# A change to a kernel

A Trainium2 kernel in raw Bass. Each change is traced through the code before it is run; then its result is given, and at the end why.

## The kernel

This version passes the check below. Parts that the changes do not touch are left out, as marked.

~~~python
import concourse.bass as bass
from concourse import mybir
from concourse.alu_op_type import AluOpType as ALU
from contextlib import ExitStack
F32 = mybir.dt.float32
BF16 = mybir.dt.bfloat16
I32 = mybir.dt.int32
ACT = mybir.ActivationFunctionType
AX = mybir.AxisListType
P = 128
KEY_BIAS = 0x10000000
FIELD = 0x1FFF
# ... lines 13 to 56 left out
PLANS = {"first": sort_plan(FIRST_W, True), "second": sort_plan(SECOND_W, True), "route": sort_plan(ROUTE_W, False)}
WIDTHS = {"first": FIRST_W, "second": SECOND_W, "route": ROUTE_W}
TURNS = {net: [s for s in PLANS[net][0] if s[0] == "turn"] for net in PLANS}
def gnn_ffn_kernel(nc, x, src, dst, gnn_W, gnn_b, W_gat, att_src, att_dst, b_gat, ln_gamma, ln_beta,
# ... lines 61 to 64 left out
    EXP, _, HID = W1.shape
    HEADS = att_src.shape[0]
    FEAT = HEADS * EXP
    ROW = FEAT + 2 * HEADS
    DX = D + ROW
    WX = DX + ROW
    NX = DX + 6
    KC = D // P
    FC = HID // P
    NB = -(-N // P)
    NBP = NB + 1
    TAIL = N - (NB - 1) * P
    CHUNKS = 2
    RAW_W = (500, 1101)
    MORE = 64
    C_E = (P * RAW_W[0], P * 1024 + MORE * (RAW_W[1] - 1024))
    C_COUNTED = (C_E[0], P * RAW_W[1])
    C_W = (FIRST_W, SECOND_W)
    assert sum(C_E) == E1
    WIN = 2
# ... lines 85 to 90 left out
    C_WINS = [-(-e // G) for e in C_E]
    C_STEPS = [w + NB - 1 for w in C_WINS]
    WIN_FROM, STEP_FROM = (0, C_WINS[0]), (0, C_STEPS[0])
    WINS, STEPS = sum(C_WINS), sum(C_STEPS)
    halves = lambda n: [(0, n)] if n <= 300 else [(0, n // 2), (n // 2, n)]
    STEP_PARTS = [halves(n) for n in C_STEPS]
# ... lines 97 to 101 left out
    HQ = 10
    DIGITS_FROM, DIGITS_END = 64, 24
    ROUTE_MARKS = 98
    MARKS = NB
    GG = EXP - 1
    CHT = 4
    NCH = NB // CHT
    REST = NB - NCH * CHT
    GW = -(-(E2 + P * MARKS) // (P * GG * NCH))
    HCOLS = E2_W
    TG = (E2 + P * MARKS) // P
    LAST_W = TG - GW * (GG * NCH - 1)
# ... lines 114 to 119 stand in the diff
    ctx = ExitStack()
    with ctx:
        dram = lambda n, s, d=F32: nc.dram_tensor(n, s, d, kind="Internal").ap()
        brow_d = dram("brow_d", (3, WX), BF16)
        keys2_d = dram("keys2_d", (P * ROUTE_W,), I32)
        h_d = dram("h_d", (NBP * P, DX))
        xT_d = dram("xT_d", (P, NBP, KC * P))
        tab_d = dram("tab_d", (P * NBP, ROW))
        y_d = dram("y_d", (NB * P, EXP, D))
        sums_d = dram("sums_d", (P * TG, ROW))
        def sb(name, shape, dt=F32):
            return ctx.enter_context(nc.sbuf_tensor(name, shape, dt))
        def sem(name):
            return ctx.enter_context(nc.semaphore(name))
        BLOCKS = {net: -(-WIDTHS[net] // P) for net in WIDTHS}
        T_W = {net: BLOCKS[net] * P for net in WIDTHS}
        SORT_AREA = max(2 * T_W["route"] + 2 * E2_W + FIRST_W * 2 + 2 * RAW_W[1] + C_STEPS[1] + 2 * HCOLS + STEPS, 11460)
        big = sb("big", [P, NBP * NX + SORT_AREA])
        nodes = big[:, 0:NBP * NX]
        nodes3 = nodes.rearrange("p (n c) -> p n c", c=NX)
        node_stats = nodes3[:, :, DX:NX]
        o = NBP * NX
# ... lines 142 to 148 left out
        edge_rows = big[:, raw_at:raw_at + 2 * FIRST_W + 2 * RAW_W[1]]
        ROWS_AT = (0, 2 * FIRST_W)
        rows_raw, cols_raw = [], []
        for c in range(CHUNKS):
            rows_raw.append(big[:, o:o + RAW_W[c]].bitcast(I32))
            cols_raw.append(big[:, o + (FIRST_W, RAW_W[1])[c]:o + (FIRST_W, RAW_W[1])[c] + RAW_W[c]].bitcast(I32))
            o += 2 * (FIRST_W, RAW_W[1])[c]
        tile_rows = [edge_rows[:, ROWS_AT[c]:ROWS_AT[c] + C_W[c]] for c in range(CHUNKS)]
        tile_cols = [edge_rows[:, ROWS_AT[c] + (FIRST_W, RAW_W[1])[c]:ROWS_AT[c] + (FIRST_W, RAW_W[1])[c] + C_W[c]].bitcast(I32)
                     for c in range(CHUNKS)]
        block_over = big[:, o:o + C_STEPS[1]]
        o += C_STEPS[1]
# ... lines 161 to 164 left out
        assert o <= NBP * NX + SORT_AREA
        area = [NBP * NX]
        def over(*shape):
            size = 1
            for d in shape:
# ... lines 170 to 172 left out
            if len(shape) == 1:
                return columns
            if len(shape) == 2:
                return columns.rearrange("p (a b) -> p a b", a=shape[0])
            return columns.rearrange("p (a b c) -> p a b c", a=shape[0], b=shape[1])
        edge_ring = over(GG, GW, ROW)
        head_row = over(ROW)
        gat_slot = over(GG, GW).bitcast(I32)
        b_first, b_in, b_reset = over(GW), over(GW), over(GW)
        e_blk = over(GW, HEADS)
        m_run = over(GW + 1, HEADS)
        expo = over(GW, 2 * HEADS)
        keep = over(GW, HEADS)
# ... lines 186 to 193 left out
        nsum = over(NB, ROW)
# ... lines 195 to 199 left out
        assert area[0] <= NBP * NX + SORT_AREA
        gathered = sb("gathered", [P, RING, WIN, DX])
        flat = gathered[:, :, :, :].rearrange("p r t c -> p (r t c)")
# ... lines 203 to 211 stand in the diff
        wraw = flat[:, 8 * D + 4 * DX:10 * D + 4 * DX].rearrange("p (k c) -> p k c", k=KC)
        wt = flat[:, 10 * D + 4 * DX:10 * D + 4 * DX + KC * WX].rearrange("p (k c) -> p k c", k=KC)
# ... lines 214 to 217 left out
        ident = sb("ident", [P, P])
        iota_c = sb("iota_c", [P, P])
# ... lines 220 to 222 left out
        bits = sb("bits", [P, 1], I32)
        sign = sb("sign", [P, 1])
# ... lines 225 to 232 stand in the diff
        ring_tab = late[32:33, 0:STEPS].bitcast(I32)
        node_tab = late[64:65, 0:STEPS].bitcast(I32)
# ... lines 235 to 237 left out
        assert 2 * STEPS + LAY_MAX <= CHT * KC * P + NBP * ROW
        xc = late[:, 0:CHT * KC * P].rearrange("p (n c) -> p n c", n=CHT)
        table = late[:, CHT * KC * P:].rearrange("p (n f) -> p n f", f=ROW)
# ... lines 241 to 247 left out
        IDX_W = GW * GG * NCH
        flags = sb("flags", [P, IDX_W + 2 * (TG + 1)])
        edge_idx = flags[:, 0:IDX_W].bitcast(I32)
# ... lines 251 to 256 stand in the diff
        brow = mid[0:1, 1216:1216 + 2 * WX].rearrange("p (a c) -> p a c", a=2)
        brow_parts = late[0:1, 0:3 * WX // 2].bitcast(BF16).rearrange("p (a c) -> p a c", a=3)
# ... lines 259 to 261 left out
        wg = sb("wg", [P, KC, ROW])
# ... lines 263 to 270 left out
        tails_t = step_iota[0:NS, 0:4 * P].rearrange("p (a c) -> p a c", a=4)
# ... lines 272 to 275 left out
        SPILL_PARTS = [(a, min(a + BANK_NODES, NB), at) for a, at in zip(range(0, NB, BANK_NODES), (6, 7, 0))]
        head_node = sb("head_node", [P, 2])
        head_i = sb("head_i", [P, 3], I32)
        ps = ctx.enter_context(nc.psum_tensor("ps", [P, 8 * 512], F32))
        bank = lambda b: ps[:, b * 512:(b + 1) * 512]
        h_banks = [ps[:, b * 512:(b + 2) * 512].rearrange("p (t c) -> p t c", t=2) for b in (2, 6)]
        ps_step = [bank(2 + j)[:, 0:DX] for j in range(PRING)]
# ... lines 283 to 288 stand in the diff
                S[name] = sem(name)
            return S[name]
        raw_in, w_in, w2_in = [s("raw_in0"), s("raw_in1")], s("w_in"), s("w2_in")
# ... lines 292 to 313 left out
        xn2_ready, xn2_turned, xT2_ready = s("xn2_ready"), s("xn2_turned"), s("xT2_ready")
        xT_stored = [s("xT_stored0"), s("xT_stored1")]
        wg_ready, wg_summed = s("wg_ready"), s("wg_summed")
# ... lines 317 to 322 stand in the diff
        head_in, block_steps, block_expo, block_exp, block_summed = (
            s("head_in"), s("block_steps"), s("block_expo"), s("block_exp"), s("block_summed"))
        block_stored = [s(f"block_stored{g}") for g in range(GG)]
# ... lines 326 to 353 left out
        UNITS = NBP // 2
# ... lines 355 to 368 left out
        stat_tiles = lambda gap: range(min(STAT_FIRST + STAT_TILES * gap, NBP), min(STAT_FIRST + STAT_TILES * (gap + 1), NBP))
        NORM_PARTS = X_PARTS
        VAR_GAP = {-(-(NORM_PARTS[m + 1] - STAT_FIRST) // STAT_TILES): m for m in (1, 2)}
        COST = {"low": 1.37, "high": 1.35, "flip": 0.5, "lay": 1.2, "tiles": 5.0, "keys": 4.0, "save": 0.3, "flags": 9.0}
        def place(entries, first, last):
            total = sum(COST.get(entry[0], 0.7) for _, entry in entries)
            where, at, spent = [], first, 0.0
            for net, entry in entries:
                at = max(at, first + int((last - first - 8) * spent / total))
# ... lines 378 to 401 left out
        for at, net, entry in SIDE:
# ... lines 403 to 412 left out
        def upper_halves(net, which):
# ... lines 414 to 416 left out
            rest = max(width - whole - d, 0)
# ... lines 418 to 433 left out
        def _(sp):
# ... lines 435 to 445 left out
            for q, a in enumerate((att_src, att_dst)):
                sp.dma_start(att[:, q, :], a.rearrange("(o h) e -> o (h e)", o=1).to_broadcast([P, FEAT])).then_inc(wg_in, 16)
# ... lines 448 to 451 left out
            for raw, edges in ((rows_raw[1], src), (cols_raw[1], dst)):
                split = C_E[0] + P * 1024
                sp.dma_start(raw[:, 0:1024], edges[C_E[0]:split].rearrange("(p t) -> p t", p=P)).then_inc(raw_in[1], 16)
                sp.dma_start(raw[0:MORE, 1024:RAW_W[1]], edges[split:E1].rearrange("(p t) -> p t", p=MORE)).then_inc(raw_in[1], 16)
# ... lines 456 to 458 left out
            for q, a in enumerate((b_gat, ln_gamma, ln_beta)):
                sp.dma_start(gpar[:, q, :], a.rearrange("(o f) -> o f", o=1).to_broadcast([P, FEAT])).then_inc(w2_in, 16)
# ... lines 461 to 478 left out
            def note_window(i, j):
                sp.wait_ge(rows_in[j], 32 * i + 32)
                sp.sem_inc(landed, 1)
            def free_window(w):
                steps = sp.value_load(free_tab[0:1, bass.ds(w, 1)], min_val=1, max_val=STEPS)
                sp.wait_ge(step_done, steps)
                sp.sem_inc(slot_free, 1)
# ... lines 486 to 509 left out
            sp.dma_start(tab_d.rearrange("(p n) f -> p n f", p=P), table[:, :, :]).then_inc(table_stored, 16)
            def store_xT(u, par):
                sp.wait_ge(xT2_ready, u + 1)
                sp.dma_start(xT_d[:, bass.ds(2 * u, 2), :], xT[:, par, :].rearrange("p (t c) -> p t c", t=2)).then_inc(xT_stored[par], 16)
# ... lines 514 to 519 left out
            def load_chunk(start, tiles):
                sp.dma_start(xc[:, 0:tiles, :], xT_d[:, bass.ds(start, tiles), :]).then_inc(xc_in, 16)
            def expert_outputs(i, start, tiles, next_start, blocks):
                for e in range(EXP):
                    if e == EXP - 1 and next_start is not None:
                        sp.wait_ge(up_done, (i + 1) * EXP * FC)
                        load_chunk(next_start, CHT)
                    sp.wait_ge(y_copied, EXP * i + e + 1)
                    sp.dma_start(y_d[bass.ds(start * P, tiles * P), e, :].rearrange("(n p) c -> p n c", p=P),
                                 yst[:, e % 2, 0:tiles, :]).then_inc(y_stored[e % 2], 16)
                    if blocks and e < GG:
                        k = (i - 1) * GG + e
                        width = LAST_W if next_start is None and e == GG - 1 else GW
                        sp.wait_ge(block_summed, k + 1)
                        sp.dma_start(sums_d.rearrange("(p t) f -> p t f", p=P)[:, bass.ds(k * GW, width), :],
                                     edge_ring[:, e, 0:width, :]).then_inc(block_stored[e], 16)
            load_chunk(NCH * CHT, REST)
            expert_outputs(0, NCH * CHT, REST, 0, False)
            with sp.Fori(1, NCH) as i:
                expert_outputs(i, (i - 1) * CHT, CHT, i * CHT, True)
            expert_outputs(NCH, (NCH - 1) * CHT, CHT, None, True)
            for e in range(2):
                sp.wait_ge(y_stored[e], 16 * (NCH + 1) * EXP // 2)
            def load_final(q, j):
                sp.dma_start(fin_slot[j].rearrange("p t e c -> p t (e c)"),
                             y_d[bass.ds(q * 2 * P, 2 * P), :, :].rearrange("(t p) e c -> p t (e c)", p=P)).then_inc(fin_in[j], 16)
# ... lines 546 to 560 left out
        def _(pool):
            nc.gpsimd.memset(nodes[:, (NB - 1) * NX:NBP * NX], 0.0).then_inc(consts, 1)
            nc.gpsimd.memset(ident[:, :], 0.0).then_inc(consts, 1)
            nc.gpsimd.memset(tri[:, :], 1.0).then_inc(consts, 1)
            pool.wait_ge(consts, 3)
            nc.gpsimd.affine_select(out=ident[:, :], in_=ident[:, :], compare_op=ALU.not_equal, fill=1.0, base=0,
                                    pattern=[[-1, P]], channel_multiplier=1).then_inc(consts, 1)
            nc.gpsimd.affine_select(out=tri[:, :], in_=tri[:, :], compare_op=ALU.is_ge, fill=0.0, base=0,
                                    pattern=[[1, P]], channel_multiplier=-1).then_inc(consts, 1)
            nc.gpsimd.memset(ones[:, :], 1.0).then_inc(consts, 1)
            nc.gpsimd.memset(zero_bf[:, :], 0.0).then_inc(consts, 1)
            nc.gpsimd.iota(iota_i[:, :], [[0, 1]], base=0, channel_multiplier=1).then_inc(consts, 1)
            nc.gpsimd.iota(iota_c[:, :], [[1, P]], base=0, channel_multiplier=0,
# ... lines 574 to 580 stand in the diff
                           allow_small_or_imprecise_dtypes=True).then_inc(consts, 1)
            nc.gpsimd.memset(ones_bf[:, :], 1.0).then_inc(consts, 1)
            def normalise(u):
# ... lines 584 to 606 left out
            for c in range(CHUNKS):
                pool.wait_ge(tiles_ready, c + 1)
                for w in range(C_WINS[c]):
# ... lines 610 to 612 left out
                    for t in range(WIN):
                        at = WIN * w + t
                        nc.gpsimd.indirect_dma_start(
                            gathered[:, n % RING, t, :], None, h_d[:, :],
                            bass.IndirectOffsetOnAxis(ap=tile_cols[c][:, at:at + 1], axis=0)).then_inc(rows_in[n % RING], 16)
            pool.wait_ge(table_stored, 16)
            pool.wait_ge(slot_ready, 1)
            nc.gpsimd.indirect_dma_start(
                head_row, None, tab_d[:, :], bass.IndirectOffsetOnAxis(ap=head_i[:, 0:1], axis=0)).then_inc(head_in, 16)
            def gather_block(i, g, width, first):
                pool.wait_ge(slot_ready, GG * i + g + 2)
                if not first:
                    pool.wait_ge(block_stored[g], 16 * i)
                pool.sem_inc(gathers_begun, 1)
                for q in range(width):
                    nc.gpsimd.indirect_dma_start(
# ... lines 629 to 640 stand in the diff
            for m in range(2):
                for n in range(NODE_PARTS[m], NODE_PARTS[m + 1]):
                    nc.gpsimd.indirect_dma_start(
                        nsum[:, n, :], None, sums_d[:, :],
                        bass.IndirectOffsetOnAxis(ap=end_idx[:, n:n + 1], axis=0)).then_inc(node_sums_in[m], 16)
        @block.scalar
        def _(act):
            turns_done = [0]
            def turn_copies(net, cur, way):
# ... lines 650 to 652 left out
                if net == "first":
                    nc.scalar.activation(to[:, 0:256], bank(0)[:, 0:256], ACT.Copy).then_inc(turn_copied, 1)
                    return
                nc.scalar.activation(to[:, 0:512], bank(0), ACT.Copy)
                act.wait_ge(turned, 2 * turns_done[0])
                nc.scalar.activation(to[:, 512:1024], bank(1), ACT.Copy)
                left = WIDTHS[net] - 1024
                if way == "F":
                    nc.scalar.activation(to[:, 1024:1024 + left], bank(7)[:, 0:left], ACT.Copy).then_inc(turn_copied, 1)
                else:
                    nc.scalar.activation(to[0:left, 1024:1152], bank(7)[0:left, 0:P], ACT.Copy).then_inc(turn_copied, 1)
            steps_seen = [0]
            def shade(net, turned_before, which):
# ... lines 666 to 670 left out
                for to, frm in upper_halves(net, which):
                    last = nc.scalar.activation(to, frm, ACT.Copy)
                last.then_inc(shaded, 1)
            def count_signs(q):
                c, b = divmod(q, NBP)
                if q == 0 or q == NBP:
# ... lines 677 to 680 left out
                nc.scalar.activation(junk[:, 0:RAW_W[c]], rows_raw[c], ACT.Sign, bias=thr[:, b:b + 1],
# ... lines 682 to 686 left out
            def copy_xT(u):
# ... lines 688 to 690 left out
                nc.scalar.activation(xT[:, u % 2, :], bank(4 + u % 2), ACT.Copy).then_inc(xT_ready, 1)
            def copy_h(u):
# ... lines 693 to 697 left out
                nc.scalar.activation(hst[:, par, :, :], h_banks[par][:, :, 0:DX], ACT.Copy).then_inc(h_copied, 1)
# ... lines 699 to 709 left out
            nc.scalar.activation(wt[:, :, DX:WX], wg[:, :, :], ACT.Copy).then_inc(wt_copied, 1)
# ... lines 711 to 736 left out
            def rows_of_step(k):
# ... lines 738 to 741 left out
                if starts_load(k):
                    n = load_count(k)
                    rows_at[:] = nc.values_load_multi_w_load_instructions(
                        row_tab[0:1, k:k + n], engines=(mybir.EngineType.Activation,), min_val=0, max_val=ROWS_AT[1] + C_W[1] - WIN,
                        skip_runtime_bounds_check_because="the table holds clamped columns")[1]
                nc.scalar.activation(step_rows[:, k % ROWS_RING, :], edge_rows[:, bass.ds(rows_at[k - load_start(k)], WIN)], ACT.Copy).then_inc(rows_ready, 1)
            def digit(q):
                if q >= HQ:
                    act.wait_ge(digit_done, q + 1 - HQ)
                nc.scalar.activation(oh_hi[:, q % HQ, :], digit_axis[:, 0:64], ACT.Sign, bias=dig_hi[:, q:q + 1])
                nc.scalar.activation(oh_lo[:, q % HQ, :], digit_axis[:, :], ACT.Sign, bias=dig_lo[:, q:q + 1]).then_inc(digit_ready, 1)
# ... lines 753 to 758 left out
            for k in range(STEPS):
# ... lines 760 to 770 left out
                if RING <= k < RING + NBP:
                    count_signs(NBP + k - RING)
            act.wait_ge(var_ready, 1)
            nc.scalar.activation(std[:, :], mv[:, :, 1], ACT.Sqrt).then_inc(std_ready, 1)
            def copy_xT2(u, par, first):
# ... lines 776 to 778 left out
                nc.scalar.activation(xT[:, par, :], bank(4 + par), ACT.Copy).then_inc(xT2_ready, 1)
            for par in range(2):
                copy_xT2(par, par, True)
            with act.Fori(1, UNITS // 2) as i:
# ... lines 783 to 789 stand in the diff
                        if not (first and e < 2):
# ... lines 791 to 796 stand in the diff
                    nc.scalar.activation(yst[:, e % 2, 0:tiles, :].rearrange("p n c -> p (n c)"),
                                         ps[:, 1024:1024 + tiles * D], ACT.Copy).then_inc(y_copied, 1)
                    if blocks and e < GG:
# ... lines 800 to 807 stand in the diff
                part = slice(NODE_PARTS[m], NODE_PARTS[m + 1])
                act.wait_ge(share_expo, m + 1)
                nc.scalar.activation(shares[:, :, part, :], shares[:, :, part, :], ACT.Exp).then_inc(share_exp, 1)
# ... lines 811 to 815 left out
                for k in (range(EARLY_TILES), range(EARLY_TILES, len(PE_TILES)))[m]:
                    if k >= DIAGS:
                        act.wait_ge(fin_mul, k - DIAGS + 1)
                    for e in range(EXP):
                        last = nc.scalar.activation(diags[:, k % DIAGS, e, :], ident[:, :], ACT.Copy, scale=gate[:, e, PE_TILES[k]:PE_TILES[k] + 1])
                    last.then_inc(diag_ready, 1)
        @block.tensor
        def _(pe):
            pe.wait_ge(consts, 4)
            pe.wait_ge(w_in, 48)
            for k in range(KC):
                for m in range(KC):
                    last = nc.tensor.transpose(bank(7)[:, (k * KC + m) * P:(k * KC + m + 1) * P],
                                               wraw[:, m, k * P:(k + 1) * P], ident[:, :])
# ... lines 830 to 832 left out
            for m in range(KC):
                last = nc.tensor.matmul(bank(6)[:, 0:ROW], ones[:, :], wg[:, m, :], start=(m == 0), stop=(m == KC - 1))
            last.then_inc(wg_summed, 1)
            pe.wait_ge(wg_ready, 2)
            for k in range(KC):
                for m in range(KC):
                    nc.tensor.matmul(bank(6)[:, k * ROW:(k + 1) * ROW], wraw[:, m, k * P:(k + 1) * P], wg[:, m, :],
                                     start=(m == 0), stop=(m == KC - 1))
            for m in range(KC):
                last = nc.tensor.matmul(bank(6)[0:1, KC * ROW:(KC + 1) * ROW], bcol[:, m:m + 1], wg[:, m, :], start=(m == 0), stop=(m == KC - 1))
            last.then_inc(wt_turned, 1)
            pe.wait_ge(wt_copied, 1)
            def turn_x(u, par, ready, turned_x, first, until):
# ... lines 846 to 848 left out
                for t in range(2 * KC):
                    last = nc.tensor.transpose(bank(4 + par)[:, t * P:(t + 1) * P], xn[:, par, t * P:(t + 1) * P], ident[:, :])
                last.then_inc(turned_x, 1)
            def multiply_h(u, par, first):
# ... lines 853 to 855 left out
                for t in range(2):
                    o = h_banks[par][:, t, 0:WX]
                    for k in range(KC):
                        at = (t * KC + k) * P
# ... lines 860 to 863 left out
            def turn(net, cur, way, lay=None):
# ... lines 865 to 869 left out
                width, blocks = WIDTHS[net], BLOCKS[net]
                order = [0, 1, 2, 3] if net == "first" else [0, 1, 2, 3, 8, 4, 5, 6, 7]
                first = 2 if net == "first" else 4
                for n, b in enumerate(order):
# ... lines 874 to 876 left out
                    rows = min(P, width - b * P)
# ... lines 878 to 883 left out
            def lay_steps(c, n):
# ... lines 885 to 892 left out
                if stage == 0:
                    pe.wait_ge(sums_ready, (c + 1) * NBP)
                    nc.tensor.matmul(tab[0:NB, 0:1], signsum[:, c, 0:NB], ones[:, 0:1], start=True, stop=True)
                    nc.tensor.matmul(tab[0:NB, 1:2], signsum[:, c, 1:NBP], ones[:, 0:1], start=True, stop=True).then_inc(count_done, 1)
# ... lines 897 to 919 left out
            def step(k):
# ... lines 921 to 928 left out
                for t in range(WIN):
                    last = nc.tensor.matmul(ps_step[k % PRING], onehot[:, k % RING, t, :], flat[:, bass.ds(slot + t * DX, DX)],
                                            start=(t == 0), stop=(t == WIN - 1))
                last.then_inc(step_done, 1)
            def digit(q):
                pe.wait_ge(digit_ready, q + 1)
                nc.tensor.matmul(ps_hist, oh_lo[:, q % HQ, :], oh_hi[:, q % HQ, :], start=False, stop=False).then_inc(digit_done, 1)
# ... lines 936 to 949 left out
            turn_x(1, 1, xn2_ready, xn2_turned, True, None)
            with pe.Fori(1, UNITS // 2) as i:
# ... lines 952 to 958 stand in the diff
                    for f in range(FC):
                        if not (first and e == 0 and f < 2):
                            pe.wait_ge(act_done, (i * EXP + e) * FC + f - 1)
                        for k in range(KC):
# ... lines 963 to 968 stand in the diff
                    for n in range(tiles):
                        y = ps[:, 1024 + n * D:1024 + (n + 1) * D]
                        for f in range(FC):
# ... lines 972 to 980 stand in the diff
            last.then_inc(tails_turned, 1)
            pe.wait_ge(runs_ready, 1)
            nc.tensor.transpose(bank(5)[:, 0:NS], run_s[:, 0:P], ident[0:NS, 0:NS])
            nc.tensor.transpose(bank(5)[:, NS:2 * NS], run_m[:, 0:P], ident[0:NS, 0:NS]).then_inc(runs_turned, 1)
            pe.wait_ge(spill_ready, 1)
            for a, b, at in SPILL_PARTS:
                last = nc.tensor.matmul(bank(at)[:, 0:(b - a) * NC], spill_lo, spill_hi[:, a:b, :].rearrange("p n f -> p (n f)"),
# ... lines 988 to 990 left out
            for k, n in enumerate(PE_TILES):
# ... lines 992 to 996 left out
                for e in range(EXP):
                    last = nc.tensor.matmul(bank(k % HELD)[:, 0:D], diags[:, k % DIAGS, e, :], fin_slot[q % FR][:, t, e, :],
# ... lines 999 to 1001 left out
        def _(dve):
            V = nc.vector
            n = [0]
            def done(ins):
                n[0] += 1
                ins.then_inc(vec, 1)
                dve.wait_ge(vec, n[0])
            turns_done, shades = [0], [0]
            def shaded_step(net, which):
# ... lines 1011 to 1015 left out
                for hi, thi in upper_halves(net, (kind, 1 - cur, d)):
                    at = frm[:, 0:T_W[net] if kind == "low" else width // (2 * d) * 2 * d]
                    if len(thi.shape) == 3:
                        whole = at.shape[1]
                        lo = at.rearrange("p (b s d) -> p b s d", s=2, d=d)[:, :, 0, :]
                        tlo = to[:, 0:whole].rearrange("p (b s d) -> p b s d", s=2, d=d)[:, :, 0, :]
                    else:
                        whole = at.shape[1]
                        lo, tlo = frm[:, whole:whole + thi.shape[1]], to[:, whole:whole + thi.shape[1]]
# ... lines 1025 to 1076 left out
            def turn_begin():
                dve.sem_inc(sort_ready, 1)
# ... lines 1079 to 1085 left out
            def layer_stats():
                dve.wait_ge(stats_in, C_STEPS[1] + 1)
# ... lines 1088 to 1091 left out
                dve.sem_inc(var_ready, 1)
# ... lines 1093 to 1098 left out
            V.memset(rows_raw[1][MORE:P, 1024:RAW_W[1]], 0x3FFF).then_inc(consts, 1)
# ... lines 1100 to 1118 left out
            def chunk_tiles(c):
                net = ("first", "second")[c]
                at = PLANS[net][1]
# ... lines 1122 to 1127 left out
                dve.sem_inc(tiles_ready, 1)
            def lay_steps(c, n):
# ... lines 1130 to 1137 left out
                if stage == 0:
# ... lines 1139 to 1148 left out
                    dve.sem_inc(steps_ready, 1)
                    done(V.tensor_scalar(split_all[0:NB, :], ones[0:NB, :], small[0:NB, 5:6], None, ALU.mult))
                elif stage == 1:
                    done(V.tensor_copy(small[0:NB, 4:5], tab[0:NB, 2:3]))
                    done(V.tensor_scalar(block_over[0:NB, 0:C_STEPS[c]], step_iota[0:NB, 0:C_STEPS[c]], small[0:NB, 4:5], None, ALU.is_ge))
                    dve.sem_inc(steps_ready, 1)
                elif stage == 2:
                    V.tensor_scalar(block_base[:, k], tab[:, 0:b - a], float(P), None, ALU.mult)
                    done(V.tensor_scalar(node_tab[:, k], tab[64:65, 0:b - a], float(NX), None, ALU.mult))
                    dve.sem_inc(steps_ready, 1)
                elif stage == 3:
# ... lines 1160 to 1170 left out
                    dve.sem_inc(steps_ready, 1)
                else:
# ... lines 1173 to 1178 left out
                    dve.sem_inc(steps_ready, 1)
                    if b == C_WINS[c]:
                        dve.sem_inc(tab_ready, 1)
# ... lines 1182 to 1224 left out
            for at, which in enumerate(FIRST_STEPS):
                if at == 16:
                    dve.wait_ge(x_in[0], 16)
                    done(tile_stats(range(STAT_FIRST)))
                    for b in range(STAT_FIRST):
                        last = V.bn_aggr(mv[:, b, :], stats[:, b, :])
                    done(last)
                    variances(0)
                if at == 20:
                    attention_weights()
                if at == 23:
                    centre_weights()
                if at == 24:
# ... lines 1238 to 1251 left out
            V.tensor_scalar(last_row[:, :], ones[:, :], ident[:, P - 1:P], None, ALU.mult)
            V.tensor_scalar_add(digit_axis[:, :], iota_c[:, :], 0.5).then_inc(digits_in, 1)
# ... lines 1254 to 1265 left out
            def route_flags():
# ... lines 1267 to 1271 left out
                V.tensor_copy(head_node[:, :], head_i[:, 1:3])
                V.tensor_scalar_min(head_i[:, 0:1], head_i[:, 0:1], N - 1)
                done(V.tensor_scalar_min(edge_idx[:, 0:TG], edge_idx[:, 0:TG], N - 1))
# ... lines 1275 to 1280 stand in the diff
                V.tensor_copy(inside[:, :], key2)
                done(V.tensor_scalar(starts[:, :], key2, -1.0, 1.0, ALU.mult, ALU.add))
            def spread(k):
# ... lines 1284 to 1286 left out
                V.scalar_tensor_tensor(out=onehot[:, k % RING, :, :], in0=ps_iota.unsqueeze(1).to_broadcast([P, WIN, P]),
                                       scalar=block_base[:, k:k + 1],
                                       in1=step_rows[:, k % ROWS_RING, :].unsqueeze(2).to_broadcast([P, WIN, P]),
                                       op0=ALU.add, op1=ALU.is_equal).then_inc(onehot_ready, 1)
            nodes_at, last_col = [None], [None]
            def block_stats(k):
                dve.wait_ge(step_added, k + 1)
                V.bn_stats(nodes[:, bass.ds(last_col[0] + DX, 6)], nodes[:, bass.ds(last_col[0], D)]).then_inc(stats_in, 1)
            def add_step(k):
# ... lines 1296 to 1298 left out
                if starts_load(k):
                    n = load_count(k)
                    nodes_at[:] = nc.values_load_multi_w_load_instructions(
                        node_tab[0:1, k:k + n], engines=(mybir.EngineType.DVE,), min_val=0, max_val=NB * NX,
                        skip_runtime_bounds_check_because="a step's block is one of the NBP blocks")[1]
# ... lines 1304 to 1306 left out
                V.tensor_tensor(nodes[:, bass.ds(col, DX)], nodes[:, bass.ds(col, DX)], ps_step[k % PRING], ALU.add).then_inc(step_added, 1)
                last_col[0] = col
            def over_features(a):
                return a.unsqueeze(2).to_broadcast([P, NBP, ROW])
            own = nodes3[:, :, D:DX]
            dve.wait_ge(h_copied, UNITS)
            done(V.tensor_copy(ps_iota, iota_c[:, :]))
            V.bn_stats(node_stats[:, NB, :], nodes3[:, NB, 0:D]).then_inc(stats_in, 1)
            done(V.tensor_tensor(own, own, over_features(std[:, :]), ALU.mult))
            for k in range(STEPS):
                for net, entry in DVE_AT[k]:
# ... lines 1318 to 1324 left out
                    elif kind == "tiles":
                        chunk_tiles(1)
                    elif kind == "keys":
# ... lines 1328 to 1332 left out
                        dve.sem_inc(sort_stepped, 1)
                    elif kind == "save":
                        dve.sem_inc(keys2_ready, 1)
                    elif kind == "flags":
                        route_flags()
                    elif kind == "flip":
                        sort_step(net, entry)
                        dve.sem_inc(sort_stepped, 1)
                    else:
                        shaded_step(net, entry)
                        if FOLLOWED[net, id(entry)]:
                            dve.sem_inc(sort_stepped, 1)
# ... lines 1345 to 1356 left out
            V.tensor_tensor(table[:, :, :], own, over_features(rstd[:, :]), ALU.mult).then_inc(table_ready, 1)
            dve.sem_inc(slot_ready, 1)
            for g in range(GG):
                V.tensor_copy(gat_slot[:, g, :], edge_idx[:, g * GW:(g + 1) * GW]).then_inc(slot_ready, 1)
# ... lines 1361 to 1366 left out
            def normalise(u, par, first):
                if not first:
                    dve.wait_ge(xn2_turned, u - 1)
                for t in range(2):
                    last = V.tensor_scalar(xn[:, par, t * D:(t + 1) * D], nodes[:, bass.ds((2 * u + t) * NX, D)],
                                           mv[:, bass.ds(2 * u + t, 1), 0:1].rearrange("p a b -> p (a b)"),
                                           rstd[:, bass.ds(2 * u + t, 1)], ALU.subtract, ALU.mult)
# ... lines 1374 to 1376 left out
            with dve.Fori(1, UNITS // 2) as i:
# ... lines 1378 to 1386 left out
            V.tensor_reduce(small[:, 0:1], starts[:, 0:TG], axis=AX.X, op=ALU.max)
            done(V.tensor_reduce(small[:, 1:2], starts[:, 1:TG + 1], axis=AX.X, op=ALU.max))
# ... lines 1389 to 1393 left out
            V.tensor_scalar(spill_lo, iota_c[:, :], head_node[:, 1:2], None, ALU.is_equal)
# ... lines 1395 to 1400 left out
            V.memset(run_s[:, 0:1], 0.0)
            dve.wait_ge(head_in, 16)
            done(V.tensor_copy(carry_dst, head_row[:, FEAT + HEADS:ROW]))
# ... lines 1404 to 1410 stand in the diff
                scores, exps, kept = e_blk[:, 0:width, :], expo[:, 0:width, :], keep[:, 0:width, :]
                waits = [0]
                def after(ins):
                    waits[0] += 1
# ... lines 1415 to 1421 stand in the diff
                V.tensor_scalar(reset, starts[:, bass.ds(k * GW, width)], NEG, None, ALU.mult)
                after(V.tensor_copy(going, inside[:, bass.ds(k * GW, width)]))
                after(V.tensor_tensor(rows[:, :, FEAT + HEADS:ROW], rows[:, :, FEAT + HEADS:ROW], over_heads(first), ALU.mult))
                for h in range(HEADS):
                    last = V.tensor_tensor_scan(scores[:, :, h], going, rows[:, :, FEAT + HEADS + h], carry_dst[:, h:h + 1], ALU.mult, ALU.add)
                after(last)
                after(V.tensor_copy(carry_dst, scores[:, width - 1, :]))
                after(V.tensor_tensor(scores, scores, rows[:, :, FEAT:FEAT + HEADS], ALU.add))
                after(V.scalar_tensor_tensor(out=scores, in0=scores, scalar=0.2, in1=scores, op0=ALU.mult, op1=ALU.max))
                for h in range(HEADS):
                    last = V.tensor_tensor_scan(m_run[:, 1:width + 1, h], reset, scores[:, :, h], m_run[:, 0, h:h + 1], ALU.add, ALU.max)
                after(last)
                V.tensor_tensor(exps[:, :, 0:HEADS], scores, m_run[:, 1:width + 1, :], ALU.subtract)
                V.tensor_tensor(exps[:, :, HEADS:2 * HEADS], m_run[:, 0:width, :], m_run[:, 1:width + 1, :], ALU.subtract).then_inc(block_expo, 1)
                dve.wait_ge(block_exp, k + 1)
                V.tensor_copy(rows[:, :, NS:ROW], m_run[:, 1:width + 1, :])
                V.tensor_copy(m_run[:, 0, :], m_run[:, width, :])
                for h in range(HEADS):
                    V.tensor_tensor(rows[:, :, h * EXP:(h + 1) * EXP], rows[:, :, h * EXP:(h + 1) * EXP],
                                    exps[:, :, h].unsqueeze(2).to_broadcast([P, width, EXP]), ALU.mult)
                V.tensor_copy(rows[:, :, FEAT:NS], exps[:, :, 0:HEADS])
                after(V.scalar_tensor_tensor(out=kept, in0=exps[:, :, HEADS:2 * HEADS], scalar=1.0, in1=over_heads(going),
                                             op0=ALU.min, op1=ALU.mult))
                for f in range(NS):
                    head = f // EXP if f < FEAT else f - FEAT
                    last = V.tensor_tensor_scan(rows[:, :, f], kept[:, :, head], rows[:, :, f], carry_sum[:, f:f + 1], ALU.mult, ALU.add)
# ... lines 1448 to 1459 stand in the diff
                V.tensor_copy(tails[:, 1, h * EXP:(h + 1) * EXP], m_run[:, 0, h:h + 1].to_broadcast([P, EXP]))
            V.tensor_copy(tails[:, 1, FEAT:NS], m_run[:, 0, :]).then_inc(tails_ready, 1)
            dve.wait_ge(tails_turned, 1)
            done(V.tensor_copy(tails_t[:, :, :].rearrange("p a c -> p (a c)"), bank(4)[0:NS, :]))
# ... lines 1464 to 1471 left out
            V.tensor_scalar(row_vals[:, 0:NS], bank(5)[:, 0:NS], small[:, 4:5], None, ALU.mult)
            V.tensor_scalar(row_vals[:, NS:NS + HEADS], bank(5)[:, NS + FEAT:2 * NS], small[:, 4:5], None, ALU.mult)
            done(V.tensor_copy(row_vals[:, NS + HEADS:NC], small[:, 4:5]))
            V.scalar_tensor_tensor(out=spill_hi, in0=iota_c[:, 0:NB].unsqueeze(2).to_broadcast([P, NB, NC]), scalar=head_node[:, 0:1],
                                   in1=row_vals.unsqueeze(1).to_broadcast([P, NB, NC]),
                                   op0=ALU.is_equal, op1=ALU.mult).then_inc(spill_ready, 1)
            dve.wait_ge(spill_done, 1)
            for a, b, at in SPILL_PARTS:
                last = V.tensor_copy(carried[:, a:b, :].rearrange("p n f -> p (n f)"), bank(at)[:, 0:(b - a) * NC])
            done(last)
            done(V.tensor_scalar(den[:, :, 0], carried[:, :, NC - 1], -1.0, -NEG, ALU.add, ALU.mult))
            done(V.tensor_tensor(m_carried, carried[:, :, NS:NS + HEADS], den[:, :, 0].unsqueeze(2).to_broadcast([P, NB, HEADS]), ALU.add))
            def gates(m):
# ... lines 1485 to 1490 left out
                points, places, pick = score[:, :, part], rank[:, :, part], chosen[:, :, part]
# ... lines 1492 to 1494 left out
                over_n = lambda a: a.unsqueeze(1).to_broadcast([P, count, FEAT])
                over_f = lambda a: a.unsqueeze(2).to_broadcast([P, count, FEAT])
                over_e = lambda a: a.unsqueeze(2).to_broadcast([P, count, EXP])
                dve.wait_ge(node_sums_in[m], 16 * count)
                done(V.tensor_tensor(maxima, sums[:, :, NS:ROW], over_max, ALU.max))
                V.tensor_tensor(share[:, 0, :, :], sums[:, :, NS:ROW], maxima, ALU.subtract)
# ... lines 1501 to 1554 left out
            def add_product(k):
                x1 = nodes3[:, PE_TILES[k], 0:D]
                dve.wait_ge(fin_mul, k + 1)
                V.tensor_tensor(x1, x1, bank(k % HELD)[:, 0:D], ALU.add).then_inc(fin_step, 1)
# ... lines 1559 to 1561 left out
            dve.sem_inc(gates_ready, 1)
# ... lines 1563 to 1565 left out
            dve.sem_inc(gates_ready, 1)
# ... lines 1567 to 1587 left out
def kernel(**inputs):
# ... lines 1589 to 1598 left out
    shape = inputs["x"].shape
# ... lines 1600 to 1603 left out
~~~

## The check

Each version is built for the chip and then run in the instruction-level simulator with its race detector on. The run must end, and the outputs must be finite and agree with the reference within bounds. A version can fail by a data race, a semaphore race, a deadlock, NaN or inf, wrong values, a read of memory that it has not written, or a refusal by the build. The simulator fills memory that was never written with NaN and refuses most reads of bytes that still belong to an earlier tile. The race detector takes semaphore waits and drains, with what follows from them, as order. Queue order serves between TensorE's matmuls and transposes, except in the row-tile case below; on another engine it does not order a compute instruction's write after an earlier compute instruction's read, whatever the distance. It also counts as data races, when nothing orders them, two engines on one PSUM bank and 32-partition quadrant, reads included; two matmuls from different row tiles of one tiling mode into one bank and quadrant; and two Pool instructions in which different Q7 cores both read or both write the same 16 partitions, the cores being counted from each operand's start partition. A wait on an engine's compute instruction covers its earlier compute instructions. Most reads of SBUF or PSUM bytes last written under another tensor's name are refused, padding included.

## Change 1, to the kernel above

~~~diff
--- before.py
+++ after.py
@@ -114,6 +114,8 @@
     block_width = lambda i, g: LAST_W if i == NCH - 1 and g == GG - 1 else GW
     assert (E2 + P * MARKS) % P == 0 and 0 < LAST_W <= GW
     BLOCK_WAITS = 9
+    PICKS = 2
+    PREPS = GG * NCH - 2
     NODE_PARTS = (0, 16, NB)
     NS = FEAT + HEADS
     NC = NS + HEADS + 1
@@ -203,9 +205,16 @@
         hidden = flat[:, 0:2 * FC * CHT * P].rearrange("p (s f c) -> p s f c", s=2, f=FC)
         mid = sb("mid", [P, RING * WIN * P])
         onehot = mid[:, :].rearrange("p (r t c) -> p r t c", r=RING, t=WIN)
-        junk = sb("junk", [P, RAW_W[1]], BF16)
+        scratch = sb("scratch", [P, 64 * HQ // 2 + P * HQ // 2 + (RAW_W[1] + 1) // 2])
+        oh_hi = scratch[:, 0:64 * HQ // 2].bitcast(BF16).rearrange("p (q c) -> p q c", q=HQ)
+        oh_lo = scratch[:, 64 * HQ // 2:(64 + P) * HQ // 2].bitcast(BF16).rearrange("p (q c) -> p q c", q=HQ)
+        junk = scratch[:, (64 + P) * HQ // 2:].bitcast(BF16)[:, 0:RAW_W[1]]
+        products = scratch[:, 0:NBP * ROW].rearrange("p (n f) -> p n f", f=ROW)
+        picked_rows = scratch[:, NBP * ROW:NBP * ROW + PICKS * ROW].rearrange("p (m f) -> p m f", f=ROW)
         yst = mid[:, :].rearrange("p (s n c) -> p s n c", s=2, n=CHT)
-        step_iota = sb("step_iota", [P, C_STEPS[1]])
+        step_iota = sb("step_iota", [P, max(C_STEPS[1], 2 * PICKS * P, 4 * P)])
+        low_hot = step_iota[:, 0:PICKS * P].rearrange("p (m c) -> p m c", m=PICKS)
+        low_hot_t = step_iota[:, PICKS * P:2 * PICKS * P].rearrange("p (m c) -> p m c", m=PICKS)
         xn = flat[:, 0:4 * D].rearrange("p (u c) -> p u c", u=2)
         xT = flat[:, 4 * D:8 * D].rearrange("p (u c) -> p u c", u=2)
         hst = flat[:, 8 * D:8 * D + 4 * DX].rearrange("p (u t c) -> p u t c", u=2, t=2)
@@ -225,8 +234,6 @@
         thr = sb("thr", [P, NBP])
         signsum = sb("signsum", [P, CHUNKS, NBP])
         zero_bf = sb("zero_bf", [P, P], BF16)
-        oh_hi = sb("oh_hi", [P, HQ, 64], BF16)
-        oh_lo = sb("oh_lo", [P, HQ, P], BF16)
         digit_axis = sb("digit_axis", [P, P])
         late = sb("late", [P, CHT * KC * P + NBP * ROW])
         wait_tab = late[0:1, 0:STEPS].bitcast(I32)
@@ -251,6 +258,11 @@
         starts = flags[:, IDX_W:IDX_W + TG + 1]
         inside = flags[:, IDX_W + TG + 1:IDX_W + 2 * (TG + 1)]
         stats = sb("stats", [P, NBP, 6])
+        pick_at = stats[:, :, :].rearrange("p n s -> p (n s)")
+        LISTED = GG * NCH - 1
+        low_of = pick_at[:, 0:LISTED * PICKS]
+        high_of = pick_at[:, LISTED * PICKS:2 * LISTED * PICKS]
+        listed = lambda a: a[:, 0:LISTED * GW].rearrange("p (b q) -> p b q", q=GW)[:, :, GW - PICKS:GW]
         mv = sb("mv", [P, NBP, 2])
         std = sb("std", [P, NBP])
         rstd = sb("rstd", [P, NBP])
@@ -283,6 +295,7 @@
         ps_hist = bank(6)[:, 0:64]
         ps_iota = bank(5)[:, 0:P]
         ps_tab = [bank(1), bank(7)]
+        ps_pick = ps[:, 4 * 512:4 * 512 + NBP * ROW]
         S = {}
         def s(name):
             if name not in S:
@@ -317,6 +330,8 @@
         table_ready, table_stored, ends_ready = s("table_ready"), s("table_stored"), s("ends_ready")
         slot_ready, gathers_begun = s("slot_ready"), s("gathers_begun")
         gat_in = [s(f"gat_in{g}") for g in range(GG)]
+        low_ready, low_turned, low_copied = s("low_ready"), s("low_turned"), s("low_copied")
+        rows_picked, rows_masked, rows_chosen = s("rows_picked"), s("rows_masked"), s("rows_chosen")
         xc_in, up_done, act_done, down_done, y_copied = (s("xc_in"), s("up_done"), s("act_done"),
                                                          s("down_done"), s("y_copied"))
         y_stored = [s("y_stored0"), s("y_stored1")]
@@ -574,7 +589,7 @@
                            allow_small_or_imprecise_dtypes=True).then_inc(consts, 1)
             nc.gpsimd.iota(thr[:, :], [[-P, NBP]], base=0, channel_multiplier=0,
                            allow_small_or_imprecise_dtypes=True).then_inc(consts, 1)
-            nc.gpsimd.iota(step_iota[:, :], [[1, C_STEPS[1]]], base=0, channel_multiplier=0,
+            nc.gpsimd.iota(step_iota[:, 0:C_STEPS[1]], [[1, C_STEPS[1]]], base=0, channel_multiplier=0,
                            allow_small_or_imprecise_dtypes=True).then_inc(consts, 1)
             nc.gpsimd.iota(mark_iota[:, :], [[1, ROUTE_MARKS]], base=0, channel_multiplier=ROUTE_MARKS).then_inc(consts, 1)
             nc.gpsimd.iota(node_iota[:, :], [[P, 64]], base=0, channel_multiplier=1,
@@ -629,12 +644,12 @@
                         edge_ring[:, g, q, :], None, tab_d[:, :],
                         bass.IndirectOffsetOnAxis(ap=gat_slot[:, g, q:q + 1], axis=0)).then_inc(gat_in[g], 16)
             for g in range(GG):
-                gather_block(0, g, GW, True)
+                gather_block(0, g, GW - PICKS if g else GW, True)
             with pool.Fori(1, NCH - 1) as i:
                 for g in range(GG):
-                    gather_block(i, g, GW, False)
+                    gather_block(i, g, GW - PICKS, False)
             for g in range(GG):
-                gather_block(NCH - 1, g, block_width(NCH - 1, g), False)
+                gather_block(NCH - 1, g, GW - PICKS if g < GG - 1 else LAST_W, False)
             for g in range(GG):
                 pool.wait_ge(block_stored[g], 16 * NCH)
             pool.wait_ge(ends_ready, 1)
@@ -783,7 +798,7 @@
                 for par in range(2):
                     copy_xT2(2 * i + par, par, False)
             copy_xT2(UNITS - 1, 0, False)
-            def expert_chunk(i, tiles, first, blocks):
+            def expert_chunk(i, tiles, first, blocks, picks=()):
                 for e in range(EXP):
                     for f in range(FC):
                         act.wait_ge(up_done, (i * EXP + e) * FC + f + 1)
@@ -791,6 +806,10 @@
                             act.wait_ge(down_done, i * EXP + e - 1)
                         nc.scalar.activation(hidden[:, e % 2, f, 0:tiles * P], bank(f % 2)[:, 0:tiles * P], ACT.Gelu,
                                              bias=b1s[:, e, f:f + 1]).then_inc(act_done, 1)
+                    if e in picks:
+                        act.wait_ge(low_turned, (i - 1) * GG + e + 1)
+                        nc.scalar.activation(low_hot_t, bank(7)[:, 0:PICKS * P].rearrange("p (m c) -> p m c", m=PICKS),
+                                             ACT.Copy).then_inc(low_copied, 1)
                     act.wait_ge(down_done, i * EXP + e + 1)
                     if not (first and e < 2):
                         act.wait_ge(y_stored[e % 2], 16 * (2 * i + e // 2))
@@ -800,8 +819,9 @@
                         act.wait_ge(block_expo, (i - 1) * GG + e + 1)
                         nc.scalar.activation(expo, expo, ACT.Exp).then_inc(block_exp, 1)
             expert_chunk(0, REST, True, False)
-            with act.Fori(1, NCH + 1) as i:
-                expert_chunk(i, CHT, False, True)
+            with act.Fori(1, NCH) as i:
+                expert_chunk(i, CHT, False, True, range(GG))
+            expert_chunk(NCH, CHT, False, True, range(1))
             act.wait_ge(run_expo, 1)
             nc.scalar.activation(run_e[:, :, :], run_e[:, :, :], ACT.Exp).then_inc(run_exp, 1)
             for m in range(2):
@@ -952,7 +972,14 @@
                 for par in range(2):
                     turn_x(2 * i + par, par, xn2_ready, xn2_turned, False, xT2_ready)
             turn_x(UNITS - 1, 0, xn2_ready, xn2_turned, False, xT2_ready)
-            def expert_chunk(i, tiles, first):
+            def pick(j, m):
+                pe.wait_ge(rows_chosen, j * PICKS + m + 1)
+                flat_table = table.rearrange("p n f -> p (n f)")
+                for a in range(0, NBP * ROW, 512):
+                    b = min(a + 512, NBP * ROW)
+                    last = nc.tensor.matmul(ps_pick[:, a:b], low_hot_t[:, m, :], flat_table[:, a:b], start=True, stop=True)
+                last.then_inc(rows_picked, 1)
+            def expert_chunk(i, tiles, first, picks=(), rest=()):
                 T = tiles * P
                 pe.wait_ge(xc_in, 16 * i + 16)
                 for e in range(EXP):
@@ -963,6 +990,15 @@
                             last = nc.tensor.matmul(bank(f % 2)[:, 0:T], w1s[:, e, k, f * P:(f + 1) * P],
                                                     xc[:, 0:tiles, k * P:(k + 1) * P], start=(k == 0), stop=(k == KC - 1))
                         last.then_inc(up_done, 1)
+                    j = (i - 1) * GG + e
+                    if e in rest:
+                        for m in range(1, PICKS):
+                            pick(j - 1, m)
+                    if e in picks:
+                        pe.wait_ge(low_ready, j + 1)
+                        for m in range(PICKS):
+                            last = nc.tensor.transpose(bank(7)[:, m * P:(m + 1) * P], low_hot[:, m, :], ident[:, :])
+                        last.then_inc(low_turned, 1)
                     pe.wait_ge(act_done, (i * EXP + e + 1) * FC)
                     if not (first and e == 0):
                         pe.wait_ge(y_copied, i * EXP + e)
@@ -972,9 +1008,14 @@
                             nc.tensor.matmul(y, hidden[:, e % 2, f, n * P:(n + 1) * P], w2s[:, e, f, :], start=(f == 0), stop=False)
                         last = nc.tensor.matmul(y, ones[0:1, :], b2s[0:1, e, :], start=False, stop=True)
                     last.then_inc(down_done, 1)
+                    if e in picks:
+                        pe.wait_ge(low_copied, j + 1)
+                        pick(j, 0)
             expert_chunk(0, REST, True)
-            with pe.Fori(1, NCH + 1) as i:
-                expert_chunk(i, CHT, False)
+            expert_chunk(1, CHT, False, range(GG), range(1, GG))
+            with pe.Fori(2, NCH) as i:
+                expert_chunk(i, CHT, False, range(GG), range(GG))
+            expert_chunk(NCH, CHT, False, range(1), range(2))
             pe.wait_ge(tails_ready, 1)
             for q in range(4):
                 last = nc.tensor.transpose(bank(4)[0:NS, q * P:(q + 1) * P], tails[:, q, :], ident[:, :])
@@ -1275,6 +1316,9 @@
                 for at, low in ((head_i[:, 0:1], head_i[:, 1:2]), (edge_idx[:, 0:TG], starts[:, 0:TG].bitcast(I32))):
                     done(V.tensor_scalar(low, at, P - 1, None, ALU.bitwise_and))
                     done(V.tensor_scalar(at, at, LOW_BITS, None, ALU.logical_shift_right))
+                    if low.shape[1] > 1:
+                        for where, index in ((low_of, low), (high_of, at)):
+                            done(V.tensor_copy(where.rearrange("p (b m) -> p b m", m=PICKS), listed(index)))
                     done(V.scalar_tensor_tensor(out=at, in0=low, scalar=float(NBP), in1=at, op0=ALU.mult, op1=ALU.add))
                 V.memset(edge_idx[:, TG:], 0)
                 done(V.tensor_scalar(key2, key2, 13, 1, ALU.logical_shift_right, ALU.bitwise_and))
@@ -1404,7 +1448,7 @@
             for e in range(EXP - 1):
                 last = V.memset(upper[:, e, e + 1:], 1.0)
             done(last)
-            def router_block(i, g, more, width=GW):
+            def router_block(i, g, more, width=GW, picked=True, prepares=True):
                 k = i * GG + g
                 over_heads = lambda a: a.unsqueeze(2).to_broadcast([P, width, HEADS])
                 first, reset, going = b_first[:, 0:width], b_reset[:, 0:width], b_in[:, 0:width]
@@ -1415,7 +1459,14 @@
                     ins.then_inc(block_steps, 1)
                     dve.wait_ge(block_steps, k * BLOCK_WAITS + waits[0])
                 rows = edge_ring[:, g, 0:width, :]
-                dve.wait_ge(gat_in[g], i * (16 * GW) + 16 * width)
+                if prepares:
+                    for m in range(PICKS):
+                        last = V.tensor_scalar(low_hot[:, m, :], iota_c[:, :], low_of[:, bass.ds((k + 1) * PICKS + m, 1)], None, ALU.is_equal)
+                    last.then_inc(low_ready, 1)
+                dve.wait_ge(gat_in[g], i * (16 * (GW - PICKS)) + 16 * (width - PICKS if picked else width))
+                if picked:
+                    dve.wait_ge(rows_chosen, k * PICKS + 1)
+                    V.tensor_copy(rows[:, GW - PICKS:GW, :], picked_rows)
                 if more:
                     V.tensor_copy(gat_slot[:, g, :], edge_idx[:, bass.ds((k + GG) * GW, GW)]).then_inc(slot_ready, 1)
                 V.tensor_copy(first, starts[:, bass.ds(k * GW, width)])
@@ -1448,12 +1499,26 @@
                 after(last)
                 V.tensor_copy(carry_sum, rows[:, width - 1, 0:NS]).then_inc(block_summed, 1)
                 assert waits[0] == BLOCK_WAITS
+                if prepares:
+                    for m in range(PICKS):
+                        at = k * PICKS + m
+                        dve.wait_ge(rows_picked, at + 1)
+                        dve.wait_ge(rows_chosen, at + 1)
+                        V.scalar_tensor_tensor(out=products, in0=iota_c[:, 0:NBP].unsqueeze(2).to_broadcast([P, NBP, ROW]),
+                                               scalar=high_of[:, bass.ds((k + 1) * PICKS + m, 1)],
+                                               in1=ps_pick.rearrange("p (n f) -> p n f", f=ROW),
+                                               op0=ALU.is_equal, op1=ALU.mult).then_inc(rows_masked, 1)
+                        dve.wait_ge(rows_masked, at + 1)
+                        V.tensor_reduce(picked_rows[:, m, :], products.rearrange("p n f -> p f n"), axis=AX.X, op=ALU.add).then_inc(rows_chosen, 1)
             dve.wait_ge(table_stored, 16)
-            with dve.Fori(0, NCH - 1) as i:
+            dve.sem_inc(rows_chosen, 1)
+            for g in range(GG):
+                router_block(0, g, True, GW, g > 0)
+            with dve.Fori(1, NCH - 1) as i:
                 for g in range(GG):
                     router_block(i, g, True)
             for g in range(GG):
-                router_block(NCH - 1, g, False, block_width(NCH - 1, g))
+                router_block(NCH - 1, g, False, block_width(NCH - 1, g), g < GG - 1, g == 0)
             dve.wait_ge(block_summed, GG * NCH)
             V.tensor_copy(tails[:, 0, :], carry_sum)
             for h in range(HEADS):
~~~

### Trace

1. The hunks in order.
   - Constants `PICKS = 2` and `PREPS`.
   - `scratch` replaces `junk`, `oh_hi` and `oh_lo`, and also holds `products` and `picked_rows`. `step_iota` holds `low_hot` and `low_hot_t`.
   - The old `oh_*` buffers go. `pick_at` is laid over `stats`.
   - `ps_pick` starts at bank 4. Six semaphores are new.
   - The iota is bounded to `C_STEPS[1]`.
   - Pool gather widths shrink by `PICKS`, except for block 0 and the last block.
   - ACT copies bank 7 to `low_hot_t`.
   - PE gains `pick` and the `low_hot` transposes.
   - DVE `route_flags` fills `low_of` and `high_of`. `router_block` gets new waits, a copy of picked rows and a preparation tail.

2. Sizes. `ROUTE_MARKS = 98` and the three spill banks suggest NB = 49, NBP = 50, EXP = 4, HEADS = 4, so ROW = 24, GG = 3, NCH = 12. These are inferred, since the input lines are left out. `scratch` has 320 + 640 + 551 = 1511 columns. `products` takes 0:1200 and `picked_rows` 1200:1248, so both fit. `pick_at` uses 4 * 35 = 140 of 300 columns. `ps_pick` covers 1200 columns in banks 4 to 6, split at 512, so each matmul stays in one bank.

3. Do the picks compute the right row? `low_hot[p, c]` is one where c equals the low index. After the transpose, the matmul gives `table[low[p], :]` at partition p. The mask over n against `high_of` and the sum over n give the row `low * NBP + high`, which is the row the gather would fetch. Both index copies precede the combining instruction and sit in `done`. This closes.

4. Who still uses the overlaid bytes? The `stats` reads printed belong to the first normalisation. `products` is written after `rows_picked`, which follows PE's digit matmuls. PE's pick also waits on `low_copied`, an ACT increment that comes after every `junk`, `oh_hi` and `oh_lo` write. The printed `step_iota` read ends in `done`, before `low_hot` is written. `tails_t` is written after `tails_turned`, behind the PE reads. No fault appears in the printed lines.

5. Preparation counts. Blocks run k = 0..35. Preparation happens for k = 0..33, which is 34 times, and picked blocks are k = 1..34. In ACT, chunks 1..11 give j = 0..32 and chunk 12 gives j = 33. In PE, chunk 1 does `pick(0,1)` at e = 1, chunk 2 at e = 0 does `pick(2,1)`, and chunk 12 does `pick(32,1)` then `pick(33,1)`. `rows_chosen` is 1 at the start and 2k + 3 after preparation k. Block k + 1 waits for `(k+1)*2 + 1 = 2k + 3`. The counts match.

6. Can the three engines lock? For k = 1, PE issues `pick(0,0)` after down(e = 0). ACT copied bank 7 before waiting for that down. ACT's Exp needs DVE's `block_expo` of block 0, which precedes DVE's wait on `rows_picked`. At e = 1, PE's `pick(0,1)` needs `rows_chosen` at 2, the first reduce. The transposes for j = 1 need `low_ready` at 2, issued before block 1 waits on `gat_in`. No cycle forms, and later trips repeat this.

7. PSUM. DVE reads banks 4 to 6 before `rows_masked`, and the next pick waits for the following reduce. ACT reads bank 7 before `low_copied`, and PE waits on that before it transposes again. `low_hot_t` is overwritten only after `low_turned`, behind `pick(j-1, 1)` on PE. The Trainium skill says matmuls complete in program order, so this closes.

8. Does the new `gat_in` count agree with the Pool gathers for every g? Pool issues `gather_block(0, g, GW - PICKS if g else GW, True)`, each gather adding 16. For g = 1 and 2 the first trip adds 16(GW - 2), and DVE waits for `16 * (width - PICKS)`. For g = 0 the first trip adds 16 GW, and DVE has picked False and waits for 16 GW. Trip 0 is exact.

9. Trip i = 1. For g = 1 Pool's total is 32 GW - 64 and DVE waits for `16*(GW-2) + 16*(GW-2)` = 32 GW - 64, which is exact. For g = 0 Pool's total is 16 GW + 16(GW - 2) = 32 GW - 32, while DVE waits for 32 GW - 64. That is two full gathers short.

10. Middle and last trips, g = 0. At i = 6 Pool reaches 16 GW + 96(GW - 2) = 112 GW - 192, and DVE waits for 112 GW - 224. At i = 11 the gap is again 32. At g = 2, i = 11, 11 * 16(GW - 2) + 16 * `LAST_W` equals the wait. Only slot 0 is short, in every trip after the first.

11. Does another line make up the 32? The printed `gather_block` waits on `slot_ready` and `block_stored`, and DVE waits on `rows_chosen`. None covers this round's gathers. The wait is therefore met with up to 32 increments outstanding from GW - 2 gathers in flight. The Trainium skill warns that transfers in flight on one semaphore finish on their engines independently, so an intermediate value does not tell which bytes have landed. Different sets of increments can satisfy the same wait.

12. What follows the wait: DVE overwrites `gat_slot[:, g, :]`, which unfinished gathers may still use for their indices, and then reads the feature columns of `edge_ring` slot 0. Both accesses are unordered with the missing gathers. The ambiguous wait comes before them.

13. Forecast. The pick network closes. The fault is block 0's extra `PICKS` gathers, which the `gat_in[0]` target forgets. It is structural from i = 1, g = 0. The wait itself is the first thing met, since different DMA increments can reach its value, so a semaphore race is the likeliest report. A data race on `edge_ring` or `gat_slot` is the close second.

Verdict before the run: it fails with a semaphore race (chance of passing: 4 in 100).

### Result

The version failed with a semaphore race.

~~~text
SemaphoreRace: DVE (I-80391) waits for semaphore $172 gat_in0 >= 896, which can be met by Pool (I-6791) (incremented it to 496), Pool (I-6794) (incremented it to 512), Pool (I-6797) (incremented it to 528), Pool (I-6800) (incremented it to 544), Pool (I-6803) (incremented it to 560), Pool (I-6806) (incremented it to 576), Pool (I-6809) (incremented it to 592), Pool (I-6812) (incremented it to 608), Pool (I-6815) (incremented it to 624), Pool (I-6818) (incremented it to 640), Pool (I-6821) (incremented it to 656), Pool (I-6824) (incremented it to 672), Pool (I-6827) (incremented it to 688), Pool (I-6830) (incremented it to 704), Pool (I-6833) (incremented it to 720), Pool (I-6836) (incremented it to 736), Pool (I-6839) (incremented it to 752), Pool (I-6842) (incremented it to 768), Pool (I-6845) (incremented it to 784), Pool (I-6848) (incremented it to 800), Pool (I-6851) (incremented it 
~~~

## Trying a fix

Steps 9 to 11 found this. The 896 in the message is the i = 1 target of `gat_in0`, so GW is 30. Pool's total there is 928. The target must include block 0's `16 * PICKS` extra increments in every later slot-0 wait.

~~~diff
--- before.py
+++ after.py
@@ -1464,5 +1464,5 @@
                         last = V.tensor_scalar(low_hot[:, m, :], iota_c[:, :], low_of[:, bass.ds((k + 1) * PICKS + m, 1)], None, ALU.is_equal)
                     last.then_inc(low_ready, 1)
-                dve.wait_ge(gat_in[g], i * (16 * (GW - PICKS)) + 16 * (width - PICKS if picked else width))
+                dve.wait_ge(gat_in[g], i * (16 * (GW - PICKS)) + 16 * (width - PICKS if picked and g else width))
                 if picked:
                     dve.wait_ge(rows_chosen, k * PICKS + 1)
~~~

Slot 0 now waits for 480 at i = 0 and 928 at i = 1, then 448 more a trip, which is Pool's total each time. Slots 1 and 2 keep their exact targets, `LAST_W` included. No wait exceeds what Pool issues, so no deadlock is added. The remaining risk is a fault in the pick network or the overlays on `scratch`, `stats` and `step_iota`, hidden until now; the printed orders there close, so a pass is likelier. Chance of passing: 82 in 100.

The patched version passed the check.

The run confirms that with slot 0's target at Pool's running total nothing else in the change fails the check; the patched version was not run on a chip. The patch cures the fault: the added order is what the reads of `edge_ring` and the rewrite of `gat_slot` need, and all picks stay. Block 0's last `PICKS` gathers could instead signal a semaphore of their own, with one more wait in DVE and block 0's `gat_in` target lowered to `16 * (GW - PICKS)`; that was not run.

## Why change 1 failed

No wait orders the completions of one trip's gathers among themselves, so the wait that guards their ring slot must count all that was added to the slot's semaphore up to that trip, not a later trip's share times the trips. An increment that a wait leaves out is safe when it is ordered after the wait, or after the increments that the wait counts. The Trainium skill's DMA page gives the reason: only the full count means that all data has landed, and the engines of DMAs sharing a semaphore finish independently.

Before the change the target was `i * (16 * GW) + 16 * width`, and Pool issued `GW` gathers for every block but the last, whose `LAST_W` the `width` term covered.

On a chip, `edge_ring` rows could be read stale and `gat_slot` rewritten while gathers are outstanding, so harm is possible (not run).

The trace in hindsight. The forecast was right, and step 9 decided it. Step 10 recounts correctly: with GW = 30 its totals at i = 6 are 3168 against 3136. Step 2 rested on inferred values for NB, EXP and HEADS, and step 4 on left-out uses of `stats`, `junk` and `step_iota`. The patched version's simulator pass shows that the overlays hold in the simulator; it does not confirm the inferred values themselves. The data races on `edge_ring` and `gat_slot` named in step 12 hang on the same short wait, and the patched version does not have them.

To carry over. When a change gives one trip of a ring slot a different number of DMAs, add up the slot's cumulative increments for that trip and every later one, and compare them with the wait target for each slot separately.
